# A change to a kernel

A Trainium2 kernel in raw Bass. Each change is traced through the code before it is run; then its result is given, and at the end why.

## The inputs

From the reference program:

~~~python
kernel_name = 'mk_conv_attn_hybrid_d2_conv_nhwc256_r4_432037'
~~~

The reference program's inputs, by name, type and shape:

~~~text
x: float32 [4, 16, 16, 64]
L0_conv_offset_w: float32 [3, 3, 64, 27]
L0_conv_offset_b: float32 [1, 1, 1, 27]
L0_conv_dcn_weight: float32 [64, 64, 3, 3]
L1_attn_w_qkv: float32 [768, 64]
L1_attn_w_out: float32 [64, 256]
L1_attn_b_out: float32 [64]
L1_attn_w1: float32 [256, 64]
L1_attn_wv: float32 [256, 64]
L1_attn_w2: float32 [64, 256]
L1_attn_ln1_g: float32 [64]
L1_attn_ln1_b: float32 [64]
L1_attn_ln2_g: float32 [64]
L1_attn_ln2_b: float32 [64]
L1_ffn_U_i: float32 [64, 64]
L1_ffn_V_i: float32 [64, 64]
L1_ffn_b_i: float32 [64]
L1_ffn_U_f: float32 [64, 64]
L1_ffn_V_f: float32 [64, 64]
L1_ffn_b_f: float32 [64]
L1_ffn_U_c: float32 [64, 64]
L1_ffn_V_c: float32 [64, 64]
L1_ffn_b_c: float32 [64]
L1_ffn_U_o: float32 [64, 64]
L1_ffn_V_o: float32 [64, 64]
L1_ffn_b_o: float32 [64]
~~~

## The kernel

This version passes the check below. Parts that the changes do not touch are left out, as marked.

~~~python
from contextlib import ExitStack
import numpy as np
import concourse.bass as bass
from concourse import mybir
F32 = mybir.dt.float32
BF16 = mybir.dt.bfloat16
ALU = mybir.AluOpType
ACT = mybir.ActivationFunctionType
AX = mybir.AxisListType
P = 128
B, SIDE, C = 4, 16, 64
N = SIDE * SIDE
TAPS = 9
OFFS = 3 * TAPS
HALVES = N // P
HEADS, HD = 8, 32
HG = HEADS * HD // P
HPG = HEADS // HG
DFF = 256
FT = DFF // P
TT = 32
NT = N // TT
STEPS = TT
HC = C // 2
CHUNK = 16
LEAD = 38
FIRST = -5
OUT_LAG = 2
GN_EPS = LN_EPS = 1e-5
EARLY_COLS = 800
STEP_COLS = 1800
K_ID, K_PAIR, K_MASK, K_BASE, K_GRID = 0, 128, 256, 260, 296
K_END = 312
CW_OW, CW_DW = 0, TAPS * 2 * OFFS
CW_OB = CW_DW + TAPS * C
CW_END = CW_OB + 1
AW_QKV, AW_OUT, AW_W1, AW_WV = 0, 768, 768 + HG * C, 768 + HG * C + DFF
AW_W2 = AW_WV + DFF
AW_BO = AW_W2 + FT * C
AW_END = AW_BO + 1
LW_V, LW_U, LW_END = 0, 3 * C, 6 * C
VEC_BO, VEC_G1, VEC_B1, VEC_G2, VEC_B2 = range(5)
def hybrid_kernel(nc, x_fm2, x_fm, conv_w, attn_w, lstm_w, vecs, consts, out):
    ctx = ExitStack()
    with ctx:
        def sb(name, shape, dt=F32):
            return ctx.enter_context(nc.sbuf_tensor(name, shape, dt))
        def bank(name):
            return ctx.enter_context(nc.psum_tensor(name, [P, 512], F32))
        def sem(name):
            return ctx.enter_context(nc.semaphore(name))
        X2 = sb("X2", [P, 2, N])
        X = sb("X", [C, B, N])
        CW = sb("CW", [P, CW_END])
        AW = sb("AW", [P, AW_END])
        LW = sb("LW", [C + 1, LW_END])
        VEC = sb("VEC", [P, 5, C])
        K = sb("K", [P, K_END])
        ident = K[:, K_ID:K_ID + P]
        pair = K[:, K_PAIR:K_PAIR + P]
        head_mask = K[:, K_MASK:K_MASK + HPG]
        base = K[:, K_BASE:K_BASE + 36].rearrange("p (h k d) -> p h k d", h=2, d=2)
        grid = K[:, K_GRID:K_GRID + SIDE]
        OW = CW[:, CW_OW:CW_DW].rearrange("p (t o) -> p t o", t=TAPS)
        DW = CW[:, CW_DW:CW_OB]
        OB = CW[0:2 * OFFS, CW_OB:CW_OB + 1]
        gstat = sb("gstat", [P, 2, 6])
        gmv = sb("gmv", [P, 2, 2])
        gsq = sb("gsq", [P, 2, 1])
        gme = sb("gme", [P, 2, 2])
        gvar = sb("gvar", [P, 2, 1])
        grs = sb("grs", [P, 2, 1])
        XN = sb("XN", [P, 2, SIDE + 2, SIDE + 2])
        XC = sb("XC", [P, 2, N])
        OM = sb("OM", [2 * OFFS, 2, N])
        POS = sb("POS", [P, 2, B, TAPS, HALVES])
        MK = sb("MK", [P, B, TAPS, HALVES])
        HAT = sb("HAT", [P, 2, B, TAPS, HALVES, SIDE])
        A = sb("A", [P, 4, HALVES, N])
        AT = sb("AT", [P, 4, 2, HALVES, P])
        Z = sb("Z", [P, 2, B, TAPS, C])
        T0F = sb("T0F", [C, NT, B, TT])
        T0 = sb("T0", [P, NT, C])
        st0 = sb("st0", [P, NT, 6])
        mv0 = sb("mv0", [P, NT, 2])
        rs0 = sb("rs0", [P, NT, 1])
        Y = sb("Y", [P, NT, C])
        YB = sb("YB", [P, NT, C])
        TB = sb("TB", [P, NT, C])
        YF = sb("YF", [C, B, N])
        KF = sb("KF", [P, HG, B, N])
        V = sb("V", [P, B, HALVES, HEADS * HD])
        QB = sb("QB", [P, HG, B, HPG, TT])
        nmax = sb("nmax", [P, 2])
        rsum = sb("rsum", [P, 2])
        rinv = sb("rinv", [P, 2])
        E = sb("E", [P, 2, N])
        ET = sb("ET", [P, 2, HALVES, P])
        O = sb("O", [P, HG, B, TT])
        AY = sb("AY", [C, P])
        R1 = sb("R1", [P, C])
        R2 = sb("R2", [P, C])
        X1 = sb("X1", [P, C])
        GE = sb("GE", [P, FT, P])
        FF = sb("FF", [P, FT, P])
        st = sb("st", [P, 3, 6])
# ... lines 107 to 111 left out
        XT = sb("XT", [C + 1, NT, B, TT])
        VW = sb("VW", [P, 3, C])
        UW = sb("UW", [C + 1, 3, C])
        H = sb("H", [P, STEPS, B])
        HF = sb("HF", [C, B, TT])
        SA = sb("SA", [C, 2, B, 4])
        TO = sb("TO", [C, B])
        OUT = sb("OUT", [P, 2, C])
        scrap = sb("scrap", [1, 1])
        FB = sb("FB", [P, 512], BF16)
        banks = [bank(f"bank{i}") for i in range(8)]
# ... lines 123 to 126 left out
        b_ig, b_o, b_fill, b_s0, b_s1, b_et, b_pv, b_t = banks
        b_s = [b_s0, b_s1]
        b_w = [b_pv, b_t]
        CS = b_o[C:P, 0:4 * B].rearrange("p (b q) -> p b q", q=4)
        TC = b_o[C:P, 4 * B:5 * B]
        ld_x, ld_x1, ld_cw, ld_aw, ld_lw, ld_k, ld_v, zeroed = (sem(n) for n in (
            "ld_x", "ld_x1", "ld_cw", "ld_aw", "ld_lw", "ld_k", "ld_v", "zeroed"))
# ... lines 134 to 148 left out
        t_link = sem("t_link")
        st_done = sem("st_done")
        tp_link = sem("tp_link")
        lw_done, ig_mm, o_mm, gates, o_gate, u_done, cell, tanh_c, h_done = (sem(n) for n in (
            "lw_done", "ig_mm", "o_mm", "gates", "o_gate", "u_done", "cell", "tanh_c", "h_done"))
        cs_zero = sem("cs_zero")
        hf_done, out_mm, out_add, stored = (sem(n) for n in ("hf_done", "out_mm", "out_add", "stored"))
        block = ctx.enter_context(nc.Block())
        GROUPS = [(b, k) for b in range(B) for k in range(TAPS)]
        UNITS = [(hg, b) for hg in range(HG) for b in range(B)]
        NU = len(UNITS)
        LAST = NT * STEPS
        def start(m):
            return m * STEPS - LEAD
        def at(g):
            return [(m, g - start(m)) for m in range(NT) if FIRST <= g - start(m) < LEAD]
        def leaving(g):
            m, o = divmod(g - OUT_LAG, STEPS)
            return m - 1 if o == 0 and 1 <= m <= NT else None
        EVERY = range(start(0) + FIRST, LAST + OUT_LAG + 2)
        @block.sync
        def _(sp):
            sp.dma_start(X2[:], x_fm2).then_inc(ld_x, 16)
            sp.dma_start(CW[:], conv_w).then_inc(ld_cw, 16)
            sp.dma_start(AW[:], attn_w).then_inc(ld_aw, 16)
            sp.dma_start(VEC[:], vecs.rearrange("(o v) c -> o v c", o=1).to_broadcast([P, 5, C])).then_inc(ld_v, 16)
            for m in range(NT):
                sp.wait_ge(out_add, m + 1)
                if m >= 1:
                    sp.wait_ge(stored, 16 * B * m)
                for b in range(B):
                    sp.dma_start(out[b, m * TT:(m + 1) * TT, :], OUT[TT * b:TT * (b + 1), m % 2, :]).then_inc(stored, 16)
            sp.wait_ge(stored, NT * 16 * B)
        @block.gpsimd
        def _(pool):
            def link(ins, n=[0]):
                n[0] += 1
                ins.then_inc(p_link, 1)
                pool.wait_ge(p_link, n[0])
            nc.gpsimd.memset(XN[:], 0.0).then_inc(zeroed, 1)
            nc.gpsimd.memset(half_neg[:], -0.5).then_inc(zeroed, 1)
            nc.gpsimd.memset(H[:], 0.0).then_inc(zeroed, 1)
            nc.gpsimd.memset(VW[:], 0.0).then_inc(zeroed, 1)
            nc.gpsimd.memset(XT[:], 1.0).then_inc(zeroed, 1)
            nc.gpsimd.memset(SA[:], 1.0).then_inc(zeroed, 1)
            nc.gpsimd.memset(FB[:], 0.0).then_inc(zeroed, 1)
            nc.gpsimd.memset(QB[:], 0.0).then_inc(zeroed, 1)
            pool.wait_ge(zeroed, 8)
            nc.gpsimd.memset(SA[:, :, :, 0], 0.0).then_inc(zeroed, 1)
            pool.wait_ge(gn_var, 1)
            link(nc.gpsimd.tensor_scalar(gvar[:], gvar[:], GN_EPS, None, ALU.add))
            nc.gpsimd.tensor_tensor(grs[:, :, 0], gvar[:, :, 0], half_neg[:, 0:2], ALU.pow).then_inc(gn_rs, 1)
            pool.wait_ge(ld_lw, 16)
            for g, s in ((0, 0.5), (1, 1.0), (2, 0.5)):
                nc.gpsimd.tensor_scalar(VW[0:C, g, :], LW[0:C, LW_V + C * g:LW_V + C * (g + 1)], 0.5 * s, None,
                                        ALU.mult).then_inc(lw_done, 1)
                nc.gpsimd.tensor_scalar(UW[:, g, :], LW[:, LW_U + C * g:LW_U + C * (g + 1)], s, None,
                                        ALU.mult).then_inc(lw_done, 1)
            pool.wait_ge(ln0_mv, NT)
            link(nc.gpsimd.tensor_scalar(rs0[:, :, 0], mv0[:, :, 1], LN_EPS, None, ALU.add))
            nc.gpsimd.tensor_tensor(rs0[:, :, 0], rs0[:, :, 0], half_neg[:], ALU.pow).then_inc(ln0_rs, 1)
            pool.wait_ge(ld_v, 16)
            pool.wait_ge(t0_sb, 1)
            nc.gpsimd.tensor_tensor(TB[:], T0[:], VEC[:, VEC_B2:VEC_B2 + 1, :].to_broadcast([P, NT, C]),
                                    ALU.add).then_inc(yb_done, 1)
            pool.wait_ge(y_done, NT)
            nc.gpsimd.tensor_tensor(YB[:], Y[:], VEC[:, VEC_BO:VEC_BO + 1, :].to_broadcast([P, NT, C]),
                                    ALU.add).then_inc(yb_done, 1)
            for g in EVERY:
                for m, o in at(g):
                    if o in (24, 29, 32):
                        j = (24, 29, 32).index(o)
                        i = 3 * m + j + 1
                        pool.wait_ge(t_mv, i)
                        nc.gpsimd.tensor_scalar(rs[:, j, :], mv[:, j, 1:2], LN_EPS, None, ALU.add).then_inc(tp_link, 1)
                        pool.wait_ge(tp_link, i)
                        nc.gpsimd.tensor_tensor(rs[:, j, :], rs[:, j, :], half_neg[:, 0:1], ALU.pow).then_inc(t_rs, 1)
                if g > 0 and g % STEPS == 0 and g <= LAST:
                    m = g // STEPS - 1
                    if m >= 1:
                        pool.wait_ge(out_mm, m)
                    pool.wait_ge(h_done, g)
                    nc.gpsimd.tensor_copy(HF[:, :, 0:STEPS - 1], H[0:C, 1:STEPS, :].rearrange("p s b -> p b s")
                                          ).then_inc(hf_done, 1)
                    nc.gpsimd.tensor_copy(HF[:, :, STEPS - 1], H[0:C, 0, :]).then_inc(hf_done, 1)
        @block.tensor
        def _(pe):
            pe.wait_ge(ld_k, 16)
            pe.wait_ge(gn_sent, 2)
            nc.tensor.matmul(b_misc[:, 0:4], pair, gme[:].rearrange("p j s -> p (j s)"),
                             start=True, stop=True).then_inc(gn_avg, 1)
            pe.wait_ge(ld_cw, 16)
            pe.wait_ge(xn_done, 2)
            for t in range(TAPS):
                dy, dx = t // 3, t % 3
                mm = nc.tensor.matmul(b_om[0:2 * OFFS, :].rearrange("p (j y x) -> p j y x", j=2, y=SIDE), OW[:, t, :],
                                      XN[:, :, dy:dy + SIDE, dx:dx + SIDE], start=(t == 0), stop=(t == TAPS - 1))
            mm.then_inc(om_mm, 1)
            def z(i):
                b, pt = divmod(i, 2)
                r = slice(C * (b % 2), C * (b % 2) + C)
                if i >= 2:
                    pe.wait_ge(z_sb, 2 * (i - 1))
                for m in range(2):
                    nc.tensor.matmul(b_z[2 * (i % 2) + m][:, 0:288],
                                     XC[r, b // 2, P * pt:P * (pt + 1)], DW[r, 288 * m:288 * (m + 1)],
                                     start=True, stop=True).then_inc(z_mm, 1)
            pe.wait_ge(xc_done, 2)
            z(0)
            z(1)
            pe.wait_ge(om_sb, 1)
            for i in range(4):
                j, h = divmod(i, 2)
                mm = nc.tensor.transpose(b_omt[:, 54 * i:54 * (i + 1)], OM[:, j, P * h:P * (h + 1)],
                                         ident[0:54, 0:54])
            mm.then_inc(omt_done, 1)
            for i in range(2, 2 * B):
                z(i)
            def turn(g):
                pe.wait_ge(a_done, g + 1)
                if g == 0:
                    pe.wait_ge(dist, B)
                    pe.wait_ge(z_sb, 4 * B)
                if g >= 3:
                    pe.wait_ge(at_sb, g - 2)
                for pt in range(2):
                    for h in range(HALVES):
                        q = 2 * pt + h
                        mm = nc.tensor.transpose(b_at[g % 3][:, P * q:P * (q + 1)],
                                                 A[:, g % 4, h, P * pt:P * (pt + 1)], ident)
                mm.then_inc(at_mm, 1)
            def gather(g):
                b, k = GROUPS[g]
                pe.wait_ge(at_sb, g + 1)
                if k == 0 and b >= 2:
                    pe.wait_ge(t0f_done, 2 * (b - 1))
                for pt in range(2):
                    mm = nc.tensor.matmul(b_cv[b % 2][C * pt:C * (pt + 1), 0:N], Z[:, pt, b, k, :],
                                          AT[:, g % 4, pt, :, :], start=(k == 0), stop=(k == TAPS - 1))
                mm.then_inc(cv_mm, 1)
            for g in range(len(GROUPS) + 1):
                if g < len(GROUPS):
                    turn(g)
                if g >= 1:
                    gather(g - 1)
            pe.wait_ge(t0f_done, 2 * B)
            for n in range(NT):
                mm = nc.tensor.transpose(b_misc[:, C * n:C * (n + 1)], T0F[:, n, :, :].rearrange("p b t -> p (b t)"), ident[0:C, 0:C])
            mm.then_inc(t0_mm, 1)
            for i in range(2):
                for n in range(4 * i, 4 * i + 4):
                    pe.wait_ge(y_done, n + 1)
                    mm = nc.tensor.transpose(banks[1 + i][0:C, P * (n % 4):P * (n % 4 + 1)], Y[:, n, :], ident)
                mm.then_inc(yt_mm, 1)
            pe.wait_ge(ld_aw, 16)
            pe.wait_ge(yf_done, 2)
            for i in range(4):
                hg, m = divmod(i, 2)
                nc.tensor.matmul(banks[3 + i][:], AW[0:C, AW_QKV + 256 + P * hg:AW_QKV + 256 + P * (hg + 1)],
                                 YF[:, 2 * m:2 * m + 2, :], start=True, stop=True).then_inc(kv_mm, 1)
            for i in range(4):
                if i == 3:
                    pe.wait_ge(kv_sb, 1)
                bk = [banks[7], banks[1], banks[2], banks[3]][i]
                for h in range(HALVES):
                    mm = nc.tensor.matmul(bk[:, 256 * h:256 * (h + 1)], YF[:, i, P * h:P * (h + 1)],
                                          AW[0:C, AW_QKV + 512:AW_QKV + 768], start=True, stop=True)
                mm.then_inc(kv_mm, 1)
            pe.wait_ge(kv_sb, 8)
            def queries(m):
                if m >= 1:
                    pe.wait_ge(et_sb, NU * m)
                for hg in range(HG):
                    mm = nc.tensor.matmul(b_et[:, P * hg:P * (hg + 1)], AW[0:C, AW_QKV + P * hg:AW_QKV + P * (hg + 1)],
                                          YF[:, :, TT * m:TT * (m + 1)], start=True, stop=True)
                mm.then_inc(q_mm, 1)
                return 4 * HG * P
            def scores(m, u):
                hg, b = UNITS[u]
                i = NU * m + u
                if b == 0:
                    pe.wait_ge(q_done, NU * m + HPG * (hg + 1))
                if i >= 2:
                    pe.wait_ge(e_done, i - 1)
                nc.tensor.matmul(b_s[i % 2][:, 0:N], QB[:, hg, b, :, :].rearrange("p h t -> p (h t)"), KF[:, hg, b, :],
                                 start=True, stop=True).then_inc(s_mm, 1)
                return 4 * N
            def turn_probs(m, u):
                i = NU * m + u
                if u == 0:
                    pe.wait_ge(q_done, NU * (m + 1))
                elif i >= 1:
                    pe.wait_ge(et_sb, i)
                pe.wait_ge(e_norm, i + 1)
                for h in range(HALVES):
                    mm = nc.tensor.transpose(b_et[:, P * h:P * (h + 1)], E[:, i % 2, P * h:P * (h + 1)], ident)
                mm.then_inc(et_mm, 1)
                return 4 * P
            def weigh(m, u):
# ... lines 348 to 356 left out
                for h in range(HALVES):
                    mm = nc.tensor.matmul(b_w[hg][:, P * b:P * (b + 1)], V[:, b, h, P * hg:P * (hg + 1)],
                                          ET[:, i % 2, h, :], start=(h == 0), stop=(h == HALVES - 1),
                                          skip_group_check=True)
                mm.then_inc(pv_mm, 1)
                return 4 * HALVES * P
            def project(m):
                pe.wait_ge(o_done, NU * (m + 1))
                for hg in range(HG):
                    nc.tensor.matmul(b_t[:, 0:C], O[:, hg, :, :].rearrange("p b t -> p (b t)"),
                                     AW[:, AW_OUT + C * hg:AW_OUT + C * (hg + 1)], start=(hg == 0), stop=(hg == HG - 1))
                for hg in range(HG):
                    mm = nc.tensor.matmul(b_t[0:C, P:2 * P], AW[:, AW_OUT + C * hg:AW_OUT + C * (hg + 1)],
                                          O[:, hg, :, :], start=(hg == 0), stop=(hg == HG - 1))
                mm.then_inc(y_mm, 1)
                return 4 * HG * 2 * P
            def widen(m):
                pe.wait_ge(ay_done, m + 1)
                pe.wait_ge(r_done, 2 * m + 1)
                for j in range(2 * FT):
                    mm = nc.tensor.matmul(b_t[:, P * j:P * (j + 1)], AW[0:C, AW_W1 + P * j:AW_W1 + P * (j + 1)],
                                          AY[:], start=True, stop=True)
                mm.then_inc(h_mm, 1)
                return 4 * 2 * FT * P
            def narrow(m):
                pe.wait_ge(ff_done, m + 1)
                for j in range(FT):
                    mm = nc.tensor.matmul(b_t[:, 0:C], FF[:, j, :], AW[:, AW_W2 + C * j:AW_W2 + C * (j + 1)],
                                          start=(j == 0), stop=(j == FT - 1))
                mm.then_inc(ff_mm, 1)
                return 4 * FT * P
            def turn_input(m):
                pe.wait_ge(ln3_done, m + 1)
                nc.tensor.transpose(b_t[0:C, 0:P], LN3[:], ident).then_inc(xt_mm, 1)
                return 2 * P
            def turn_states(m):
                pe.wait_ge(hf_done, 2 * (m + 1))
                pe.wait_ge(xt_done, min(m + 2, NT))
                nc.tensor.transpose(b_t[:, 0:C], HF[:].rearrange("p b s -> p (b s)"), ident[0:C, 0:C]).then_inc(out_mm, 1)
                return 2 * P
            def beside(g):
# ... lines 398 to 418 left out
            def preload(s, gate, dst, width, off, first):
                m, c = divmod(s // CHUNK, STEPS // CHUNK)
                o = dst[0:C, 0:CHUNK * width].rearrange("p (s q) -> p s q", q=width)[:, :, off:off + B]
                r = XT[:, m, :, CHUNK * c:CHUNK * (c + 1)].rearrange("p b s -> p s b")
                nc.tensor.matmul(o, UW[:, gate, :], r, start=first, stop=True, skip_group_check=True)
            def preload_ig(s):
                if s >= 1:
                    pe.wait_ge(gates, s)
                pe.wait_ge(xt_done, s // STEPS + 1)
                preload(s, 0, b_ig, 2 * B, 0, True)
                preload(s, 1, b_ig, 2 * B, B, False)
            def fill(cols):
                while cols >= 128:
                    n = min(cols, 512)
                    nc.tensor.matmul(b_fill[:, 0:n], FB[:, 0:P], FB[:, 0:n], start=True, stop=True)
                    cols -= n
            for g in EVERY:
                if g == 0:
                    pe.wait_ge(lw_done, 6)
                    pe.wait_ge(zeroed, 9)
                    preload_ig(0)
                if 0 <= g < LAST:
                    sc = g % CHUNK
                    if g >= 1:
                        pe.wait_ge(h_done, g)
                    for gate in range(2):
                        for r in (slice(0, HC), slice(HC, C)):
                            mm = nc.tensor.matmul(b_ig[r, 8 * sc + 4 * gate:8 * sc + 4 * gate + 4], VW[:, gate, r],
                                                  H[:, g % STEPS, :], start=False, stop=True, skip_group_check=True)
                    mm.then_inc(ig_mm, 1)
                    if sc == 0:
                        preload(g, 2, b_o, B, 0, True)
                    nc.tensor.matmul(b_o[0:C, 4 * sc:4 * sc + 4], VW[:, 2, :], H[:, g % STEPS, :], start=False,
                                     stop=True, skip_group_check=True).then_inc(o_mm, 1)
                cols = beside(g)
                if any(o in (0, 23) for _, o in at(g)):
# ... lines 455 to 464 left out
        def _(act):
            act.dma_start(K[:], consts).then_inc(ld_k, 16)
            act.dma_start(X[:], x_fm).then_inc(ld_x1, 16)
            act.dma_start(LW[:], lstm_w).then_inc(ld_lw, 16)
            act.wait_ge(gn_rs, 1)
            act.wait_ge(xn_done, 2)
            for j in range(2):
                nc.scalar.copy(XC[:, j, :].rearrange("p (y x) -> p y x", y=SIDE), XN[:, j, 1:SIDE + 1, 1:SIDE + 1]
                               ).then_inc(xc_done, 1)
            def z_out(i):
                b, pt = divmod(i, 2)
                for m in range(2):
                    act.wait_ge(z_mm, 2 * i + m + 1)
                    nc.scalar.copy(Z[:, pt, b, :, :].rearrange("p k f -> p (k f)")[:, 288 * m:288 * (m + 1)],
                                   b_z[2 * (i % 2) + m][:, 0:288]).then_inc(z_sb, 1)
            act.wait_ge(om_mm, 1)
            nc.scalar.activation(OM[:].rearrange("p j q -> p (j q)"), b_om[0:2 * OFFS, :], ACT.Identity, bias=OB
                                 ).then_inc(om_sb, 1)
            z_out(0)
            z_out(1)
            act.wait_ge(omt_done, 1)
            for i in range(4):
                j, h = divmod(i, 2)
                src = b_omt[:, 54 * i:54 * (i + 1)].rearrange("p (b o) -> p b o", b=2)[:, :, 18:27]
                nc.scalar.activation(MK[:, 2 * j:2 * j + 2, :, h], src, ACT.Tanh, scale=0.5).then_inc(mask_act, 1)
            for b in range(B):
                v = HAT[:, :, b, :, :, :].rearrange("p d k h v -> p d (k h v)")
                act.wait_ge(dist, b + 1)
                nc.scalar.activation(v, v, ACT.Abs).then_inc(hat_abs, 1)
                act.wait_ge(hat_abs, b + 1)
                nc.scalar.activation(v, v, ACT.Relu, bias=1.0, scale=-1.0).then_inc(hat_act, 1)
                if b < 3:
                    z_out(2 * b + 2)
                    z_out(2 * b + 3)
            for g in range(len(GROUPS)):
                act.wait_ge(at_mm, g + 1)
                if g >= 4:
                    act.wait_ge(cv_mm, g - 3)
                nc.scalar.copy(AT[:, g % 4, :, :, :].rearrange("p a h q -> p (a h q)"), b_at[g % 3][:]
                               ).then_inc(at_sb, 1)
            act.wait_ge(t0_mm, 1)
            nc.scalar.copy(T0[:].rearrange("p n c -> p (n c)"), b_misc[:]).then_inc(t0_sb, 1)
            for i in range(2):
                act.wait_ge(yt_mm, i + 1)
                nc.scalar.copy(YF[:, :, P * i:P * (i + 1)].rearrange("p b (n t) -> p n b t", n=4),
                               banks[1 + i][0:C, :].rearrange("p (n b t) -> p n b t", n=4, b=B)).then_inc(yf_done, 1)
            for i in range(8):
                act.wait_ge(kv_mm, i + 1)
                if i < 4:
                    hg, m = divmod(i, 2)
                    nc.scalar.copy(KF[:, hg, 2 * m:2 * m + 2, :].rearrange("p b q -> p (b q)"), banks[3 + i][:]
                                   ).then_inc(kv_sb, 1)
                else:
                    bk = [banks[7], banks[1], banks[2], banks[3]][i - 4]
                    nc.scalar.copy(V[:, i - 4, :, :].rearrange("p h d -> p (h d)"), bk[:]).then_inc(kv_sb, 1)
            def blocks(m, hg, heads):
                act.wait_ge(q_mm, m + 1)
                if m >= 1:
                    act.wait_ge(s_mm, NU * m)
                for h in heads:
                    r = slice(HD * h, HD * (h + 1))
                    nc.scalar.mul(QB[r, hg, :, h, :], b_et[r, P * hg:P * (hg + 1)].rearrange("p (b t) -> p b t", b=B),
                                  HD ** -0.5).then_inc(q_done, 1)
            def exponents(m, u):
                i = NU * m + u
                act.wait_ge(s_max, i + 1)
                if i >= 2:
                    act.wait_ge(et_mm, i - 1)
                nc.scalar.activation(E[:, i % 2, :], b_s[i % 2][:, 0:N], ACT.Exp, bias=nmax[:, i % 2:i % 2 + 1],
                                     accum_out=rsum[:, i % 2:i % 2 + 1]).then_inc(e_done, 1)
            def turned(m, u):
                i = NU * m + u
                act.wait_ge(et_mm, i + 1)
                if i >= 2:
                    act.wait_ge(pv_mm, i - 1)
                nc.scalar.copy(ET[:, i % 2, :, :].rearrange("p h q -> p (h q)"), b_et[:, 0:N]).then_inc(et_sb, 1)
            def table_for(function):
                nc.scalar.activation(scrap[:], half_neg[0:1, 0:1], function)
            def gelu(m):
                act.wait_ge(h_mm, m + 1)
                nc.scalar.activation(GE[:].rearrange("p j q -> p (j q)"), b_t[:, 0:FT * P], ACT.Gelu).then_inc(ge_done, 1)
            act.wait_ge(zeroed, 9)
            for g in EVERY:
                if 0 <= g < LAST:
                    sc = g % CHUNK
                    act.wait_ge(ig_mm, g + 1)
                    nc.scalar.activation(SA[:, :, :, 2], b_ig[0:C, 8 * sc:8 * sc + 8].rearrange("p (g b) -> p g b", g=2),
                                         ACT.Tanh).then_inc(gates, 1)
                    act.wait_ge(o_mm, g + 1)
                    nc.scalar.activation(TO[:], b_o[0:C, 4 * sc:4 * sc + 4], ACT.Tanh).then_inc(o_gate, 1)
                    act.wait_ge(cell, g + 1)
                    nc.scalar.activation(TC, CS[:, :, 3], ACT.Tanh, scale=0.5).then_inc(tanh_c, 1)
                for m, o in at(g):
# ... lines 558 to 570 left out
        @block.vector
        def _(dve):
            def link(ins, n=[0]):
                n[0] += 1
                ins.then_inc(v_link, 1)
                dve.wait_ge(v_link, n[0])
            dve.wait_ge(ld_x, 16)
            for j in range(2):
                ins = nc.vector.bn_stats(gstat[:, j, :], X2[:, j, :])
            link(ins)
            for j in range(2):
                ins = nc.vector.bn_aggr(gmv[:, j, :], gstat[:, j, :])
            link(ins)
            nc.vector.tensor_copy(gme[:, :, 0:1], gmv[:, :, 0:1]).then_inc(gn_sent, 1)
            link(nc.vector.tensor_tensor(gsq[:], gmv[:, :, 0:1], gmv[:, :, 0:1], ALU.mult))
            nc.vector.tensor_tensor(gme[:, :, 1:2], gsq[:], gmv[:, :, 1:2], ALU.add).then_inc(gn_sent, 1)
            dve.wait_ge(gn_avg, 1)
            link(nc.vector.tensor_copy(gmv[:].rearrange("p j s -> p (j s)"), b_misc[:, 0:4]))
            link(nc.vector.tensor_tensor(gsq[:], gmv[:, :, 0:1], gmv[:, :, 0:1], ALU.mult))
            nc.vector.tensor_tensor(gvar[:], gmv[:, :, 1:2], gsq[:], ALU.subtract).then_inc(gn_var, 1)
            dve.wait_ge(zeroed, 1)
            dve.wait_ge(gn_rs, 1)
            for j in range(2):
                nc.vector.tensor_scalar(XN[:, j, 1:SIDE + 1, 1:SIDE + 1],
                                        X2[:, j, :].rearrange("p (y x) -> p y x", y=SIDE),
                                        gmv[:, j, 0:1], grs[:, j, :], ALU.subtract, ALU.mult).then_inc(xn_done, 1)
            dve.wait_ge(ld_k, 16)
# ... lines 598 to 617 left out
            def masked(b):
                dve.wait_ge(hat_act, b + 1)
                v = HAT[:, 0, b, :, :, :].rearrange("p k h v -> p (k h) v")
                m = MK[:, b, :, :].rearrange("p k h -> p (k h)")
                link(nc.vector.tensor_tensor(v, v, m[:, :, None].to_broadcast([P, TAPS * HALVES, SIDE]), ALU.mult))
            def sampled(b):
                dve.wait_ge(cv_mm, TAPS * (b + 1))
                if b == 0:
                    dve.wait_ge(ld_x1, 16)
                low, high = (b_cv[b % 2][C * i:C * (i + 1), 0:N].rearrange("p (n t) -> p n t", t=TT) for i in range(2))
                nc.vector.tensor_tensor(T0F[:, :, b, :], low, X[:, b, :].rearrange("p (n t) -> p n t", t=TT), ALU.add
                                        ).then_inc(t0f_done, 1)
                dve.wait_ge(t0f_done, 2 * b + 1)
                nc.vector.tensor_tensor(T0F[:, :, b, :], high, T0F[:, :, b, :], ALU.add).then_inc(t0f_done, 1)
            for g, (b, k) in enumerate(GROUPS):
                if k == 0:
# ... lines 634 to 637 left out
                nc.vector.tensor_tensor(A[:, g % 4, :, :].rearrange("p h (y x) -> p h y x", y=SIDE),
                                        HAT[:, 0, b, k, :, :, None].to_broadcast(sh),
                                        HAT[:, 1, b, k, :, None, :].to_broadcast(sh), ALU.mult).then_inc(a_done, 1)
                if k == 7 and b >= 1:
                    sampled(b - 1)
# ... lines 643 to 656 left out
            def largest(m, u):
                i = NU * m + u
                dve.wait_ge(s_mm, i + 1)
                nc.vector.tensor_reduce(nmax[:, i % 2:i % 2 + 1], b_s[i % 2][:, 0:N], AX.X, ALU.max, negate=True
                                        ).then_inc(s_max, 1)
            def inverse_sum(m, u):
                i = NU * m + u
                dve.wait_ge(e_done, i + 1)
                nc.vector.reciprocal(rinv[:, i % 2:i % 2 + 1], rsum[:, i % 2:i % 2 + 1]).then_inc(e_inv, 1)
            def normalised(m, u):
                i = NU * m + u
                dve.wait_ge(e_inv, i + 1)
                nc.vector.tensor_scalar(E[:, i % 2, :], E[:, i % 2, :], rinv[:, i % 2:i % 2 + 1], None, ALU.mult
                                        ).then_inc(e_norm, 1)
            def head_out(m, hg, h):
                dve.wait_ge(pv_mm, NU * m + B * (hg + 1))
                r = slice(HD * h, HD * (h + 1))
                nc.vector.tensor_copy(O[r, hg, :, :], b_w[hg][r, :].rearrange("p (b h t) -> p b h t", b=B, h=HPG)[:, :, h, :]
                                      ).then_inc(o_done, 1)
            def norm_stats(m, j, src):
                nc.vector.bn_stats(st[:, j, :], src).then_inc(st_done, 1)
            def norm_aggr(m, j):
                dve.wait_ge(st_done, 3 * m + j + 1)
                nc.vector.bn_aggr(mv[:, j, :], st[:, j, :]).then_inc(t_mv, 1)
            def norm_apply(m, j, dst, src):
                dve.wait_ge(t_rs, 3 * m + j + 1)
                return nc.vector.tensor_scalar(dst, src, mv[:, j, 0:1], rs[:, j, :], ALU.subtract, ALU.mult)
            def first(g):
                for m, o in at(g):
                    if o in range(1, 1 + 2 * NU, 2):
                        largest(m, (o - 1) // 2)
                    if o in range(2, 2 + 2 * NU, 2):
                        inverse_sum(m, (o - 2) // 2)
                    if o == 23:
                        dve.wait_ge(y_mm, m + 1)
                        nc.vector.tensor_scalar(AY[:], b_t[0:C, P:2 * P], AW[0:C, AW_BO:AW_BO + 1], None, ALU.add
                                                ).then_inc(ay_done, 1)
                    if o == 25:
                        norm_apply(m, 0, X1[:], R1[:]).then_inc(t_link, 1)
                    if o == 28:
                        dve.wait_ge(ff_mm, m + 1)
                        dve.wait_ge(t_link, 5 * m + 3)
                        nc.vector.tensor_tensor(R2[:], b_t[:, 0:C], X1[:], ALU.add).then_inc(r_done, 1)
                    if o == 30:
                        norm_apply(m, 1, R2[:], R2[:]).then_inc(t_link, 1)
                    if o == 31:
                        dve.wait_ge(t_link, 5 * m + 5)
                        nc.vector.tensor_tensor(T1[:, m, :], R2[:], TB[:, m, :], ALU.add).then_inc(t1_done, 1)
                    if o == 33:
                        norm_apply(m, 2, LN3[:], T1[:, m, :]).then_inc(ln3_done, 1)
# ... lines 707 to 710 left out
                if leaving(g - 1) is not None:
# ... lines 712 to 715 left out
                    nc.vector.scalar_tensor_tensor(out=OUT[:, m % 2, :], in0=b_t[:, 0:C], scalar=0.5, in1=T1[:, m, :],
                                                   op0=ALU.mult, op1=ALU.add).then_inc(out_add, 1)
            def second(g):
                for m, o in at(g):
# ... lines 720 to 726 left out
                    if o == 23:
                        nc.vector.tensor_tensor(R1[:], b_t[:, 0:C], YB[:, m, :], ALU.add).then_inc(r_done, 1)
                    if o == 24:
                        norm_aggr(m, 0)
# ... lines 731 to 762 left out
            for g in EVERY:
# ... lines 764 to 773 left out
                if cell_step:
                    dve.wait_ge(gates, g + 1)
                    dve.wait_ge(u_done, g + 1)
                    nc.vector.tensor_tensor_scan(CS.rearrange("p b q -> p (b q)"),
                                                 SA[:, 0, :, :].rearrange("p b q -> p (b q)"),
                                                 SA[:, 1, :, :].rearrange("p b q -> p (b q)"), 0.0,
                                                 op0=ALU.add, op1=ALU.mult).then_inc(cell, 1)
                third(g)
                if cell_step:
# ... lines 783 to 786 left out
                    nc.vector.scalar_tensor_tensor(out=H[0:C, (g + 1) % STEPS, :], in0=TO[:], scalar=1.0, in1=TC,
                                                   op0=ALU.add, op1=ALU.mult).then_inc(h_done, 1)
def shape_constants():
    k = np.zeros((P, K_END), np.float32)
# ... lines 791 to 802 left out
def packed(i):
    f = {n: np.asarray(a) for n, a in i.items()}
    x = f["x"].reshape(B // 2, 2, N, C)
    a = {}
    a["x_fm2"] = np.ascontiguousarray(x.transpose(1, 3, 0, 2).reshape(P, 2, N))
    a["x_fm"] = np.ascontiguousarray(f["x"].reshape(B, N, C).transpose(2, 0, 1))
    cw = np.zeros((P, CW_END), np.float32)
    ow = f["L0_conv_offset_w"].reshape(TAPS, C, OFFS).transpose(1, 0, 2)
    dw = f["L0_conv_dcn_weight"].transpose(1, 2, 3, 0).reshape(C, TAPS * C)
    for h in range(2):
        r = slice(C * h, C * (h + 1))
        cw[r, 0:CW_DW].reshape(C, TAPS, 2, OFFS)[:, :, h, :] = ow
        cw[r, CW_DW:CW_OB] = dw
        cw[OFFS * h:OFFS * (h + 1), CW_OB] = f["L0_conv_offset_b"].reshape(OFFS)
    a["conv_w"] = cw
    aw = np.zeros((P, AW_END), np.float32)
    aw[0:C, AW_QKV:AW_OUT] = f["L1_attn_w_qkv"].T
    aw[:, AW_OUT:AW_W1] = f["L1_attn_w_out"].T.reshape(HG, P, C).transpose(1, 0, 2).reshape(P, HG * C)
    aw[0:C, AW_W1:AW_WV] = f["L1_attn_w1"].T
    aw[0:C, AW_WV:AW_W2] = f["L1_attn_wv"].T
    aw[:, AW_W2:AW_BO] = f["L1_attn_w2"].T.reshape(FT, P, C).transpose(1, 0, 2).reshape(P, FT * C)
    aw[0:C, AW_BO] = f["L1_attn_b_out"]
# ... lines 825 to 834 left out
def kernel(**inputs):
    import concourse.bacc as _bacc
    from concourse.bass_utils import run_bass_kernel_spmd as _run
    nc = _bacc.Bacc("TRN2", target_bir_lowering=False, num_devices=1)
    arrays = packed(inputs)
    args = [nc.dram_tensor(f"in_{n}", a.shape, F32, kind="ExternalInput").ap() for n, a in arrays.items()]
    out = nc.dram_tensor("out_0_dram", (B, N, C), F32, kind="ExternalOutput").ap()
    hybrid_kernel(nc, *args, out)
    r = _run(nc, [{f"in_{n}": a for n, a in arrays.items()}], core_ids=[0])
    return r.results[0]["out_0_dram"].reshape(B, SIDE, SIDE, C)
~~~

## The check

Each version is built for the chip and then run in the instruction-level simulator with its race detector on. The run must end, and the outputs must be finite and agree with the reference within bounds. A version can fail by a data race, a semaphore race, a deadlock, NaN or inf, wrong values, a read of memory that it has not written, or a refusal by the build. The simulator fills memory that was never written with NaN and refuses most reads of bytes that still belong to an earlier tile.

## Change 1, to the kernel above

~~~diff
--- before.py
+++ after.py
@@ -28,11 +28,12 @@
 OUT_LAG = 2
 GN_EPS = LN_EPS = 1e-5
 EARLY_COLS = 800
+WARM_COLS = (5120, 4096)
+GROUP_COLS = 256
 STEP_COLS = 1800
 K_ID, K_PAIR, K_MASK, K_BASE, K_GRID = 0, 128, 256, 260, 296
 K_END = 312
-CW_OW, CW_DW = 0, TAPS * 2 * OFFS
-CW_OB = CW_DW + TAPS * C
+CW_OW, CW_OB = 0, TAPS * 2 * OFFS
 CW_END = CW_OB + 1
 AW_QKV, AW_OUT, AW_W1, AW_WV = 0, 768, 768 + HG * C, 768 + HG * C + DFF
 AW_W2 = AW_WV + DFF
@@ -40,7 +41,7 @@
 AW_END = AW_BO + 1
 LW_V, LW_U, LW_END = 0, 3 * C, 6 * C
 VEC_BO, VEC_G1, VEC_B1, VEC_G2, VEC_B2 = range(5)
-def hybrid_kernel(nc, x_fm2, x_fm, conv_w, attn_w, lstm_w, vecs, consts, out):
+def hybrid_kernel(nc, x_fm2, x_fm, conv_w, dcn_w, attn_w, lstm_w, vecs, consts, out):
     ctx = ExitStack()
     with ctx:
         def sb(name, shape, dt=F32):
@@ -52,6 +53,7 @@
         X2 = sb("X2", [P, 2, N])
         X = sb("X", [C, B, N])
         CW = sb("CW", [P, CW_END])
+        DW = sb("DW", [P, 2, TAPS * C])
         AW = sb("AW", [P, AW_END])
         LW = sb("LW", [C + 1, LW_END])
         VEC = sb("VEC", [P, 5, C])
@@ -61,8 +63,7 @@
         head_mask = K[:, K_MASK:K_MASK + HPG]
         base = K[:, K_BASE:K_BASE + 36].rearrange("p (h k d) -> p h k d", h=2, d=2)
         grid = K[:, K_GRID:K_GRID + SIDE]
-        OW = CW[:, CW_OW:CW_DW].rearrange("p (t o) -> p t o", t=TAPS)
-        DW = CW[:, CW_DW:CW_OB]
+        OW = CW[:, CW_OW:CW_OB].rearrange("p (t o) -> p t o", t=TAPS)
         OB = CW[0:2 * OFFS, CW_OB:CW_OB + 1]
         gstat = sb("gstat", [P, 2, 6])
         gmv = sb("gmv", [P, 2, 2])
@@ -87,7 +88,7 @@
         Y = sb("Y", [P, NT, C])
         YB = sb("YB", [P, NT, C])
         TB = sb("TB", [P, NT, C])
-        YF = sb("YF", [C, B, N])
+        YF = sb("YF", [P, B, N])
         KF = sb("KF", [P, HG, B, N])
         V = sb("V", [P, B, HALVES, HEADS * HD])
         QB = sb("QB", [P, HG, B, HPG, TT])
@@ -97,7 +98,7 @@
         E = sb("E", [P, 2, N])
         ET = sb("ET", [P, 2, HALVES, P])
         O = sb("O", [P, HG, B, TT])
-        AY = sb("AY", [C, P])
+        AY = sb("AY", [P, P])
         R1 = sb("R1", [P, C])
         R2 = sb("R2", [P, C])
         X1 = sb("X1", [P, C])
@@ -152,6 +153,7 @@
         lw_done, ig_mm, o_mm, gates, o_gate, u_done, cell, tanh_c, h_done = (sem(n) for n in (
             "lw_done", "ig_mm", "o_mm", "gates", "o_gate", "u_done", "cell", "tanh_c", "h_done"))
         cs_zero = sem("cs_zero")
+        ld_dw, fb_zero = sem("ld_dw"), sem("fb_zero")
         hf_done, out_mm, out_add, stored = (sem(n) for n in ("hf_done", "out_mm", "out_add", "stored"))
         block = ctx.enter_context(nc.Block())
         GROUPS = [(b, k) for b in range(B) for k in range(TAPS)]
@@ -170,6 +172,7 @@
         def _(sp):
             sp.dma_start(X2[:], x_fm2).then_inc(ld_x, 16)
             sp.dma_start(CW[:], conv_w).then_inc(ld_cw, 16)
+            sp.dma_start(DW[:], dcn_w).then_inc(ld_dw, 16)
             sp.dma_start(AW[:], attn_w).then_inc(ld_aw, 16)
             sp.dma_start(VEC[:], vecs.rearrange("(o v) c -> o v c", o=1).to_broadcast([P, 5, C])).then_inc(ld_v, 16)
             for m in range(NT):
@@ -191,9 +194,10 @@
             nc.gpsimd.memset(VW[:], 0.0).then_inc(zeroed, 1)
             nc.gpsimd.memset(XT[:], 1.0).then_inc(zeroed, 1)
             nc.gpsimd.memset(SA[:], 1.0).then_inc(zeroed, 1)
-            nc.gpsimd.memset(FB[:], 0.0).then_inc(zeroed, 1)
+            nc.gpsimd.memset(YF[:], 0.0).then_inc(zeroed, 1)
+            nc.gpsimd.memset(AY[:], 0.0).then_inc(zeroed, 1)
             nc.gpsimd.memset(QB[:], 0.0).then_inc(zeroed, 1)
-            pool.wait_ge(zeroed, 8)
+            pool.wait_ge(zeroed, 9)
             nc.gpsimd.memset(SA[:, :, :, 0], 0.0).then_inc(zeroed, 1)
             pool.wait_ge(gn_var, 1)
             link(nc.gpsimd.tensor_scalar(gvar[:], gvar[:], GN_EPS, None, ALU.add))
@@ -233,10 +237,18 @@
                     nc.gpsimd.tensor_copy(HF[:, :, STEPS - 1], H[0:C, 0, :]).then_inc(hf_done, 1)
         @block.tensor
         def _(pe):
+            def fill(cols):
+                while cols >= 128:
+                    n = min(cols, 512)
+                    nc.tensor.matmul(b_fill[:, 0:n], FB[:, 0:P], FB[:, 0:n], start=True, stop=True)
+                    cols -= n
+            pe.wait_ge(fb_zero, 1)
+            fill(WARM_COLS[0])
             pe.wait_ge(ld_k, 16)
             pe.wait_ge(gn_sent, 2)
             nc.tensor.matmul(b_misc[:, 0:4], pair, gme[:].rearrange("p j s -> p (j s)"),
                              start=True, stop=True).then_inc(gn_avg, 1)
+            fill(WARM_COLS[1])
             pe.wait_ge(ld_cw, 16)
             pe.wait_ge(xn_done, 2)
             for t in range(TAPS):
@@ -246,13 +258,13 @@
             mm.then_inc(om_mm, 1)
             def z(i):
                 b, pt = divmod(i, 2)
-                r = slice(C * (b % 2), C * (b % 2) + C)
                 if i >= 2:
                     pe.wait_ge(z_sb, 2 * (i - 1))
                 for m in range(2):
                     nc.tensor.matmul(b_z[2 * (i % 2) + m][:, 0:288],
-                                     XC[r, b // 2, P * pt:P * (pt + 1)], DW[r, 288 * m:288 * (m + 1)],
+                                     XC[:, b // 2, P * pt:P * (pt + 1)], DW[:, b % 2, 288 * m:288 * (m + 1)],
                                      start=True, stop=True).then_inc(z_mm, 1)
+            pe.wait_ge(ld_dw, 16)
             pe.wait_ge(xc_done, 2)
             z(0)
             z(1)
@@ -264,6 +276,8 @@
             mm.then_inc(omt_done, 1)
             for i in range(2, 2 * B):
                 z(i)
+            def fill_loop(cols):
+                nc.tensor.matmul(banks[7][:, 0:cols], FB[:, 0:P], FB[:, 0:cols], start=True, stop=True)
             def turn(g):
                 pe.wait_ge(a_done, g + 1)
                 if g == 0:
@@ -291,6 +305,7 @@
                     turn(g)
                 if g >= 1:
                     gather(g - 1)
+                    fill_loop(GROUP_COLS)
             pe.wait_ge(t0f_done, 2 * B)
             for n in range(NT):
                 mm = nc.tensor.transpose(b_misc[:, C * n:C * (n + 1)], T0F[:, n, :, :].rearrange("p b t -> p (b t)"), ident[0:C, 0:C])
@@ -301,10 +316,11 @@
                     mm = nc.tensor.transpose(banks[1 + i][0:C, P * (n % 4):P * (n % 4 + 1)], Y[:, n, :], ident)
                 mm.then_inc(yt_mm, 1)
             pe.wait_ge(ld_aw, 16)
+            pe.wait_ge(zeroed, 10)
             pe.wait_ge(yf_done, 2)
             for i in range(4):
                 hg, m = divmod(i, 2)
-                nc.tensor.matmul(banks[3 + i][:], AW[0:C, AW_QKV + 256 + P * hg:AW_QKV + 256 + P * (hg + 1)],
+                nc.tensor.matmul(banks[3 + i][:], AW[:, AW_QKV + 256 + P * hg:AW_QKV + 256 + P * (hg + 1)],
                                  YF[:, 2 * m:2 * m + 2, :], start=True, stop=True).then_inc(kv_mm, 1)
             for i in range(4):
                 if i == 3:
@@ -312,14 +328,14 @@
                 bk = [banks[7], banks[1], banks[2], banks[3]][i]
                 for h in range(HALVES):
                     mm = nc.tensor.matmul(bk[:, 256 * h:256 * (h + 1)], YF[:, i, P * h:P * (h + 1)],
-                                          AW[0:C, AW_QKV + 512:AW_QKV + 768], start=True, stop=True)
+                                          AW[:, AW_QKV + 512:AW_QKV + 768], start=True, stop=True)
                 mm.then_inc(kv_mm, 1)
             pe.wait_ge(kv_sb, 8)
             def queries(m):
                 if m >= 1:
                     pe.wait_ge(et_sb, NU * m)
                 for hg in range(HG):
-                    mm = nc.tensor.matmul(b_et[:, P * hg:P * (hg + 1)], AW[0:C, AW_QKV + P * hg:AW_QKV + P * (hg + 1)],
+                    mm = nc.tensor.matmul(b_et[:, P * hg:P * (hg + 1)], AW[:, AW_QKV + P * hg:AW_QKV + P * (hg + 1)],
                                           YF[:, :, TT * m:TT * (m + 1)], start=True, stop=True)
                 mm.then_inc(q_mm, 1)
                 return 4 * HG * P
@@ -374,7 +390,7 @@
                 pe.wait_ge(ay_done, m + 1)
                 pe.wait_ge(r_done, 2 * m + 1)
                 for j in range(2 * FT):
-                    mm = nc.tensor.matmul(b_t[:, P * j:P * (j + 1)], AW[0:C, AW_W1 + P * j:AW_W1 + P * (j + 1)],
+                    mm = nc.tensor.matmul(b_t[:, P * j:P * (j + 1)], AW[:, AW_W1 + P * j:AW_W1 + P * (j + 1)],
                                           AY[:], start=True, stop=True)
                 mm.then_inc(h_mm, 1)
                 return 4 * 2 * FT * P
@@ -427,15 +443,10 @@
                 pe.wait_ge(xt_done, s // STEPS + 1)
                 preload(s, 0, b_ig, 2 * B, 0, True)
                 preload(s, 1, b_ig, 2 * B, B, False)
-            def fill(cols):
-                while cols >= 128:
-                    n = min(cols, 512)
-                    nc.tensor.matmul(b_fill[:, 0:n], FB[:, 0:P], FB[:, 0:n], start=True, stop=True)
-                    cols -= n
             for g in EVERY:
                 if g == 0:
                     pe.wait_ge(lw_done, 6)
-                    pe.wait_ge(zeroed, 9)
+                    pe.wait_ge(zeroed, 10)
                     preload_ig(0)
                 if 0 <= g < LAST:
                     sc = g % CHUNK
@@ -502,11 +513,12 @@
                     act.wait_ge(cv_mm, g - 3)
                 nc.scalar.copy(AT[:, g % 4, :, :, :].rearrange("p a h q -> p (a h q)"), b_at[g % 3][:]
                                ).then_inc(at_sb, 1)
+            act.wait_ge(zeroed, 10)
             act.wait_ge(t0_mm, 1)
             nc.scalar.copy(T0[:].rearrange("p n c -> p (n c)"), b_misc[:]).then_inc(t0_sb, 1)
             for i in range(2):
                 act.wait_ge(yt_mm, i + 1)
-                nc.scalar.copy(YF[:, :, P * i:P * (i + 1)].rearrange("p b (n t) -> p n b t", n=4),
+                nc.scalar.copy(YF[0:C, :, P * i:P * (i + 1)].rearrange("p b (n t) -> p n b t", n=4),
                                banks[1 + i][0:C, :].rearrange("p (n b t) -> p n b t", n=4, b=B)).then_inc(yf_done, 1)
             for i in range(8):
                 act.wait_ge(kv_mm, i + 1)
@@ -543,7 +555,7 @@
             def gelu(m):
                 act.wait_ge(h_mm, m + 1)
                 nc.scalar.activation(GE[:].rearrange("p j q -> p (j q)"), b_t[:, 0:FT * P], ACT.Gelu).then_inc(ge_done, 1)
-            act.wait_ge(zeroed, 9)
+            act.wait_ge(zeroed, 10)
             for g in EVERY:
                 if 0 <= g < LAST:
                     sc = g % CHUNK
@@ -574,6 +586,7 @@
                 n[0] += 1
                 ins.then_inc(v_link, 1)
                 dve.wait_ge(v_link, n[0])
+            nc.vector.memset(FB[:], 0.0).then_inc(fb_zero, 1)
             dve.wait_ge(ld_x, 16)
             for j in range(2):
                 ins = nc.vector.bn_stats(gstat[:, j, :], X2[:, j, :])
@@ -588,7 +601,7 @@
             link(nc.vector.tensor_copy(gmv[:].rearrange("p j s -> p (j s)"), b_misc[:, 0:4]))
             link(nc.vector.tensor_tensor(gsq[:], gmv[:, :, 0:1], gmv[:, :, 0:1], ALU.mult))
             nc.vector.tensor_tensor(gvar[:], gmv[:, :, 1:2], gsq[:], ALU.subtract).then_inc(gn_var, 1)
-            dve.wait_ge(zeroed, 1)
+            dve.wait_ge(zeroed, 10)
             dve.wait_ge(gn_rs, 1)
             for j in range(2):
                 nc.vector.tensor_scalar(XN[:, j, 1:SIDE + 1, 1:SIDE + 1],
@@ -689,7 +702,7 @@
                         inverse_sum(m, (o - 2) // 2)
                     if o == 23:
                         dve.wait_ge(y_mm, m + 1)
-                        nc.vector.tensor_scalar(AY[:], b_t[0:C, P:2 * P], AW[0:C, AW_BO:AW_BO + 1], None, ALU.add
+                        nc.vector.tensor_scalar(AY[0:C, :], b_t[0:C, P:2 * P], AW[0:C, AW_BO:AW_BO + 1], None, ALU.add
                                                 ).then_inc(ay_done, 1)
                     if o == 25:
                         norm_apply(m, 0, X1[:], R1[:]).then_inc(t_link, 1)
@@ -808,13 +821,15 @@
     a["x_fm"] = np.ascontiguousarray(f["x"].reshape(B, N, C).transpose(2, 0, 1))
     cw = np.zeros((P, CW_END), np.float32)
     ow = f["L0_conv_offset_w"].reshape(TAPS, C, OFFS).transpose(1, 0, 2)
+    dcn = np.zeros((P, 2, TAPS * C), np.float32)
     dw = f["L0_conv_dcn_weight"].transpose(1, 2, 3, 0).reshape(C, TAPS * C)
     for h in range(2):
         r = slice(C * h, C * (h + 1))
-        cw[r, 0:CW_DW].reshape(C, TAPS, 2, OFFS)[:, :, h, :] = ow
-        cw[r, CW_DW:CW_OB] = dw
+        cw[r, 0:CW_OB].reshape(C, TAPS, 2, OFFS)[:, :, h, :] = ow
+        dcn[r, h] = dw
         cw[OFFS * h:OFFS * (h + 1), CW_OB] = f["L0_conv_offset_b"].reshape(OFFS)
     a["conv_w"] = cw
+    a["dcn_w"] = dcn
     aw = np.zeros((P, AW_END), np.float32)
     aw[0:C, AW_QKV:AW_OUT] = f["L1_attn_w_qkv"].T
     aw[:, AW_OUT:AW_W1] = f["L1_attn_w_out"].T.reshape(HG, P, C).transpose(1, 0, 2).reshape(P, HG * C)
~~~

### Trace

1. Hunks in order.
- Constants: WARM_COLS and GROUP_COLS are added. CW_DW goes, so CW_OB = 9*2*27 = 486 and CW_END = 487.
- Signature: gains `dcn_w`. A new SBUF tensor DW is [P, 2, 576]; OW now ends at CW_OB.
- YF and AY grow from 64 to 128 partitions.
- Semaphores ld_dw and fb_zero are added. SP gains one DMA into DW.
- Pool: the FB memset goes, YF and AY memsets come, the wait becomes 9.
- PE: `fill` moves to the top. Fills run before and after the gn_avg matmul, on banks[2].
- z(i): contracts over all 128 partitions after waiting on ld_dw.
- `fill_loop` writes banks[7] once per gather.
- K, V, query and widen matmuls take 128 rows of AW, YF and AY. PE waits zeroed 10.
- ACT waits zeroed 10 and writes YF[0:C].
- DVE memsets FB, waits zeroed 10, writes AY[0:C].
- Host: a separate `dcn` array.

2. Host packing and argument order. The dict receives x_fm2, x_fm, conv_w, dcn_w, attn_w, and the rest unchanged. The signature reads `x_fm2, x_fm, conv_w, dcn_w, attn_w, lstm_w, vecs, consts, out`. The positions match. `cw[r, 0:CW_OB]` has 486 columns and reshapes to 64 x 9 x 2 x 27 = 486 per row. Splitting the last axis of a row slice stays a view, so the assignment reaches cw. Column 486 holds the bias, and OB reads CW[0:54, 486:487]. No printed line still names CW_DW.

3. Does the 128-row z matmul mix two images? `dcn[r, h] = dw` fills partitions 0-63 of slot 0 and 64-127 of slot 1; the rest is zero from np.zeros. X2 is packed with partition = (half, channel) and j = b//2, and XC keeps that layout.
- i=0: b=0 reads XC[:, 0, 0:128] against DW[:, 0, ...]. Rows 64-127 hold image 1, times zero.
- i=3: b=1, pt=1 reads XC[:, 0, 128:256] against DW[:, 1, ...]. Only rows 64-127 count, image 1.
- i=7: b=3 reads XC[:, 1, 128:256] with slot 1.
XC is finite and written in full by the two ACT copies behind `pe.wait_ge(xc_done, 2)`, so zero times it is zero. The sums equal the old ones. Columns 288*m to 288*(m+1), m=0,1, cover 576.

4. Who orders DW before its read? `sp.dma_start(DW[:], dcn_w).then_inc(ld_dw, 16)` and `pe.wait_ge(ld_dw, 16)` before z(0). One DMA owns the semaphore, so 16 means all of it landed, as the Trainium skill's DMA page says. The shapes [128, 2, 576] agree on both sides.

5. The zeroed count. Memsets before the Pool wait are XN, half_neg, H, VW, XT, SA, YF, AY, QB: nine. `pool.wait_ge(zeroed, 9)` therefore needs all of them, and SA column 0 gives the tenth. Every printed cross-engine wait asks for 10, the total, so no subset can meet it. Could DVE's wait of 10 before XN close a cycle? Pool reaches the tenth increment before `pool.wait_ge(gn_var, 1)` and waits only on its own memsets. It cannot block. A lower value in an unseen DVE line after this wait would already be satisfied with everything done.

6. FB moved engines. Its one writer is `nc.vector.memset(FB[:], 0.0).then_inc(fb_zero, 1)`, DVE's first instruction, with no wait ahead. PE's first wait is fb_zero 1. Later fills on PE follow that wait. FB is bf16 [128, 512]; lhsT is 128 columns and N at most 512 fp32, one bank. No cycle: DVE first needs PE at gn_avg, and PE then needs only ld_k and gn_sent.

7. YF upper rows. Pool zeroes all of YF. ACT writes YF[0:C] after `act.wait_ge(zeroed, 10)`, so memset and copy are ordered. PE reads rows 64-127 after `pe.wait_ge(zeroed, 10)` and rows 0-63 after yf_done 2. AW rows 64-127 in columns 0-767 are zeros in `aw`, whose QKV assignment touches `aw[0:C]` alone. Zero times zero adds nothing, for K (columns 256-511), V (512-767) and queries (0-255).

8. AY upper rows. Zeroed by Pool; DVE passed zeroed 10 near its start, long before `AY[0:C, :]`. PE's widen follows zeroed 10 and ay_done. Rows 64-127 of columns 896-1407 (W1 and WV) are zeros, since the assignments again use 0:C. The DVE operands for AY[0:C] all start at partition 0.

9. The fills on banks[2] at the start. fill(5120) is ten matmuls of 512, before any other PSUM use printed. fill(4096) is eight, issued after the gn_avg matmul, while DVE may read b_misc[:, 0:4]. Is b_misc banks[2]? Its definition is left out. Later PE turns Y into banks[1] and banks[2], while K and V use 3 to 7, 1, 2, 3; banks[0] is the one spared, which fits b_misc there, but that is indirect. Anything else in banks[2], such as b_om or a b_z bank, is written later by PE with start=True, in order. PE writes landing in issue order is stated on the Trainium skill's PSUM page.

10. fill_loop on banks[7]. The loop runs gather(0) to gather(35), each followed by a 256-column write to bank 7. During it ACT reads the three b_at banks and DVE the two b_cv banks. If bank 7 were one of the five, a start=True write would wipe a partial convolution or collide with a reader. The alias lines are left out. Five loop banks plus b_misc use six of eight, leaving two free; a separate function naming banks[7] rather than banks[2] fits bank 7 being one of them. No printed line shows a clash. Bank 7's earlier occupant, if a z, om or omt bank, is drained: turn(0) waits `z_sb, 4 * B` and `dist, B` before the first fill. The next printed user is V's first matmul, i=0, on the same engine. If b_misc were bank 7, its statistics were read long before and T0's transposes come after the loop.

11. Remaining places. `fill` is still in scope in the later loop, where b_fill is the same bank. Space grows by 4608 - 2304 = 2304 bytes per partition, and the printed tensors sum to roughly 130 KiB. Two more semaphores fit.

12. Weighing. All dataflow checks close: packing, zero halves, the counts of 9 and 10, and FB's new writer. The riskiest access is fill_loop's write to banks[7], whose only printed support is the bank usage around it; the riskiest fully printed one is the 128-row YF read, closed by `pe.wait_ge(zeroed, 10)`. The forecast is a pass, with the remaining doubt on a PSUM conflict.

Verdict before the run: it passes the check (chance of passing: 86 in 100).

### Result

The version passed the check.

## Why change 1 passed

A near version failed with a data race:

~~~text
RaceCondition: Serialization hazard (Pool instruction with Q7 core 4 writing SBUF partitions 64-79 then Pool instruction with Q7 core 0 writing SBUF partitions 64-79): the earlier instruction is Pool instruction #9 and engine Pool is only synchronized with Pool instructions through #4 when the current instruction issues; two Q7 cores both reading, or both writing, the same 16 SBUF partitions at the same time can corrupt data and hang the Pool engine (seen on trn2 hardware). Make the Pool engine wait for the earlier instruction's completion before it issues the current one.
Earlier instruction:
[cut]
~~~

From that version to this one:

~~~diff
--- before.py
+++ after.py
@@ -195,6 +195,6 @@
             nc.gpsimd.memset(XT[:], 1.0).then_inc(zeroed, 1)
             nc.gpsimd.memset(SA[:], 1.0).then_inc(zeroed, 1)
-            nc.gpsimd.memset(YF[C:P], 0.0).then_inc(zeroed, 1)
-            nc.gpsimd.memset(AY[C:P], 0.0).then_inc(zeroed, 1)
+            nc.gpsimd.memset(YF[:], 0.0).then_inc(zeroed, 1)
+            nc.gpsimd.memset(AY[:], 0.0).then_inc(zeroed, 1)
             nc.gpsimd.memset(QB[:], 0.0).then_inc(zeroed, 1)
             pool.wait_ge(zeroed, 9)
@@ -514,4 +514,5 @@
                 nc.scalar.copy(AT[:, g % 4, :, :, :].rearrange("p a h q -> p (a h q)"), b_at[g % 3][:]
                                ).then_inc(at_sb, 1)
+            act.wait_ge(zeroed, 10)
             act.wait_ge(t0_mm, 1)
             nc.scalar.copy(T0[:].rearrange("p n c -> p (n c)"), b_misc[:]).then_inc(t0_sb, 1)
@@ -601,5 +602,5 @@
             link(nc.vector.tensor_tensor(gsq[:], gmv[:, :, 0:1], gmv[:, :, 0:1], ALU.mult))
             nc.vector.tensor_tensor(gvar[:], gmv[:, :, 1:2], gsq[:], ALU.subtract).then_inc(gn_var, 1)
-            dve.wait_ge(zeroed, 1)
+            dve.wait_ge(zeroed, 10)
             dve.wait_ge(gn_rs, 1)
             for j in range(2):
~~~

The fragile place is the run of Pool memsets with no wait between them. The rule comes from the message: two Q7 cores writing the same 16 partitions in unordered Pool instructions is a hazard. Cores are counted from the operand's start partition.

In the near version `nc.gpsimd.memset(YF[C:P], 0.0)` starts at partition 64, so core 0 writes 64-79. An earlier memset starting at 0 and reaching past 64 has core 4 there. The printed part of the message does not name the pair by code line; likely it is `memset(XT[:], 1.0)`, whose C + 1 = 65 rows reach partition 64. If Pool #5 is the XN memset, #9 is XT (numbering not printed). AY[C:P] has the same start.

Now `nc.gpsimd.memset(YF[:], 0.0)` and `nc.gpsimd.memset(AY[:], 0.0)` start at 0, as every neighbour does, so each core keeps its own partitions until `pool.wait_ge(zeroed, 9)`.

The wider memsets also cover rows 0-63, which ACT and DVE write later. `act.wait_ge(zeroed, 10)` stands before the copy into YF[0:C]. `dve.wait_ge(zeroed, 10)` precedes the write of AY[0:C]. What happens without those waits: not run.

On a chip. No chip run of this version is shown, and a pass in the simulator leaves that open.

The trace in hindsight. The forecast was right. Steps 5, 7 and 8 decided it in part: nine memsets, a tenth increment, and ACT and DVE ordered behind 10. No step asked which Q7 core writes which partitions, although step 1 listed the new Pool memsets; that risk closes because both start at partition 0. Steps 9 and 10 rested on left-out lines for where b_misc, b_at, b_cv and the other aliases lie; the pass settles, for the simulator, that fill_loop on banks[7] and the fills on banks[2] meet no conflict it detects.

To carry over. When a Pool memset is added or narrowed among Pool instructions with no wait between them, compare start partitions: operands that overlap from different starts can put two Q7 cores on the same 16 partitions. If it is widened to start at 0, check that later writers of the extra rows wait for it.
